# A change to a kernel

A Trainium2 kernel in raw Bass. Each change is traced through the code before it is run; then its result is given, and at the end why.

## The inputs

From the reference program:

~~~python
kernel_name = 'mk_recurrent_d1_jaxref_r4_f74a61'
~~~

The reference program's inputs, by name, type and shape:

~~~text
L0_attn_x: float32 [16, 512, 256]
L0_attn_W_down: float32 [256, 128]
L0_attn_b_down: float32 [128]
L0_attn_W_in: float32 [128, 512]
L0_attn_conv_w: float32 [256, 4]
L0_attn_conv_b: float32 [256]
L0_attn_W_x: float32 [256, 64]
L0_attn_W_dt: float32 [32, 256]
L0_attn_b_dt: float32 [256]
L0_attn_A_log: float32 [256, 16]
L0_attn_D_skip: float32 [256]
L0_attn_W_out: float32 [256, 128]
L0_attn_ln_g: float32 [128]
L0_attn_ln_b: float32 [128]
L0_attn_W_up: float32 [128, 256]
L0_attn_b_up: float32 [256]
L0_ffn_gate: float32 [256, 8]
L0_ffn_W1: float32 [8, 256, 512]
L0_ffn_b1: float32 [8, 512]
L0_ffn_W2: float32 [8, 512, 256]
L0_ffn_b2: float32 [8, 256]
~~~

## The kernel

This version passes the check below. Parts that the changes do not touch are left out, as marked.

~~~python
from contextlib import ExitStack
import concourse.bass as bass
from concourse import mybir
ALU = mybir.AluOpType
ACT = mybir.ActivationFunctionType
AX = mybir.AxisListType
F32 = mybir.dt.float32
BF16 = mybir.dt.bfloat16
I32 = mybir.dt.int32
U32 = mybir.dt.uint32
P = 128
NSEQ, L, D = 16, 512, 256
TT = L // P
KD = D // P
BD = 128
DIN = 256
NH = DIN // P
NST = 16
TAPS = 4
DTR = 32
E, HID = 8, 512
KH = HID // P
TOP_K = 2
EPS = 1e-5
PAIRS = NST // 2
TOKENS = NSEQ * L
UNIT = 8
NU = TOKENS // (UNIT * P)
RING = 4
ROW = D + 2
SLOTS = 512
ST = SLOTS // P
REGION = TOKENS + SLOTS
NO_TOKEN = float(1 << 20)
TILES = 3 * (NSEQ - 2)
assert TILES >= TOP_K * TOKENS // SLOTS + E
NT = TILES + 1
FRONT = ["V0", "V1", "Z0", "Z1", "X", "D0", "D1"]
FRONT_AT = {4: ["V0"], 5: ["V1"], 6: ["Z0", "Z1"], 9: ["X"], 11: ["D0", "D1"]}
BACK = ["M", "MT", "S0", "S1"]
BACK_AT = {5: ["M"], 7: ["MT"], 8: ["S0", "S1"]}
TILE_JOBS = ["h0", "h1", "h2", "h3", "T0", "T1", "o0", "o1"]
def tile_jobs(q, n):
    m = q * NST + n
    return [(x // 8, TILE_JOBS[x % 8]) for x in range(3 * m // 2, 3 * (m + 1) // 2)]
def build(nc, x, W_down, b_down, W_in, conv_w, conv_b, W_x, W_dt, b_dt, A_log, D_skip, W_out, ln_g, ln_b,
          W_up, b_up, gate, W1, b1, W2, b2, out, slots_dram, f_dram, s_dram):
    with ExitStack() as ctx:
        def sb(name, shape, dt=F32):
            return ctx.enter_context(nc.sbuf_tensor(name, shape, dt))
        def ps(name):
            return ctx.enter_context(nc.psum_tensor(name, [P, 512], F32))
        def sem(name):
            return ctx.enter_context(nc.semaphore(name))
# ... lines 55 to 77 left out
        before = sb("before", [P, P])
        ones = sb("ones", [P, P])
# ... lines 80 to 90 left out
        def part(*shape):
            nonlocal taken
            size = 1
            for k in shape:
                size *= k
            flat = shared[:, taken:taken + size]
            taken += size
            names = "abcd"[:len(shape)]
            if len(shape) == 1:
                return flat
            return flat.rearrange(f"p ({' '.join(names)}) -> p {' '.join(names)}",
                                  **{k: v for k, v in list(zip(names, shape))[1:]})
# ... lines 103 to 131 left out
        picked = sb("picked", [P, UNIT, E])
        weight = sb("weight", [P, UNIT, E])
        slot = sb("slot", [P, UNIT, E])
        is_hi = sb("is_hi", [P, UNIT, E])
        w_hi = sb("w_hi", [P, UNIT, E])
        w_lo = sb("w_lo", [P, UNIT, E])
        e_hi = sb("e_hi", [P, UNIT, E])
        small = sb("small", [P, 8, UNIT])
        slot_lo = sb("slot_lo", [P, RING, UNIT], U32)
        slot_hi = sb("slot_hi", [P, RING, UNIT], U32)
        next_slot = sb("next_slot", [P, E])
        iotas_i = sb("iotas_i", [P, 3 * E + 16 + NT], I32)
        iotas = sb("iotas", [P, 3 * E + 16 + NT])
        list_start = iotas[:, 0:E]
        token2 = iotas[:, E:2 * E]
        expert_no = iotas[:, 2 * E:3 * E]
        tile_marks = iotas[:, 3 * E:3 * E + 16]
        tile_no = iotas[:, 3 * E + 16:]
        counts = sb("counts", [P, E])
        tiles_in = sb("tiles_in", [P, E])
        tiles_end = sb("tiles_end", [P, E])
        over_mark = sb("over_mark", [P, E, 16])
        past = sb("past", [P, NT, E])
        tile_first = sb("tile_first", [P, NT])
        tile_row = sb("tile_row", [P, NT])
        xz = sb("xz", [P, 2, 2 * NH, L])
        xdbl = sb("xdbl", [64, L])
        bc = sb("bc", [96, 2, L], BF16)
        bc_rest = sb("bc_rest", [32, L])
        bc_mid = sb("bc_mid", [32, L], BF16)
        dt_v = sb("dt_v", [P, NH, L])
        dt_m = sb("dt_m", [P, NH, L])
        dt = sb("dt", [P, 2, NH, L])
        u_sb = sb("u_sb", [P, 2, NH, L])
        decay = sb("decay", [P, 2, NH, L])
        drive = sb("drive", [P, NH, L])
        state = sb("state", [P, 4, NH, L])
# ... lines 169 to 187 left out
        pM = ps("pM")
# ... lines 189 to 198 left out
        iotas_float = sem("iotas_float")
# ... lines 200 to 214 left out
        r_h_read = sem("r_h_read")
        r_step = sem("r_step")
        r_step2 = sem("r_step2")
        r_exp = sem("r_exp")
        r_mask = sem("r_mask")
        r_place = sem("r_place")
        r_place_read = sem("r_place_read")
# ... lines 222 to 291 left out
        def front_count(f, job):
            return f * len(FRONT) + FRONT.index(job) + 1
        def back_count(b, job):
            return b * len(BACK) + BACK.index(job) + 1
        def tile_pos(i, job):
            return 2 + i * len(TILE_JOBS) + TILE_JOBS.index(job) + 1
        def tile_of(k, q, t):
            return 6 * k + 3 * q + t, (q + t) % 2, 3 * k + (3 * q + t) // 2
        def later(s, n, back=4):
            return n >= back or not isinstance(s, int) or s > 0
# ... lines 302 to 306 left out
        def column(v, n):
            return v.rearrange("(c p) -> p c", p=P) if n > 1 else v.rearrange("(p c) -> p c", c=1)
# ... lines 309 to 331 left out
        def _(sp):
            def load_unit(u):
                if u >= RING:
                    sp.wait_ge(r_scattered[u % RING], 16 * 2 * UNIT * (u // RING))
                sp.dma_start(rows[u % RING][:, :, 0:D], x_units[u]).then_inc(x_loaded[u % RING], 16)
            def load_tile(i, buf):
                row = sp.value_load(tile_table[0:1, 0, bass.ds(i, 1)], min_val=0, max_val=E * REGION)
                e = sp.value_load(tile_table[0:1, 1, bass.ds(i, 1)], min_val=0, max_val=E - 1)
                sp.dma_start(slot_rows[buf], slots_dram[bass.ds(row, SLOTS), :].rearrange(
                    "(c p) w -> p c w", p=P)).then_inc(tile_loaded[buf], 16)
                sp.dma_start(w1[buf], W1[bass.ds(e, 1)].rearrange("o (k p) h -> p (o k) h", p=P)).then_inc(
                    tile_loaded[buf], 16)
                sp.dma_start(w2[buf], W2[bass.ds(e, 1)].rearrange("o (k p) d -> p (o k) d", p=P)).then_inc(
                    tile_loaded[buf], 16)
                sp.dma_start(b2_wide[buf], b2[bass.ds(e, 1)].rearrange("o d -> (o d)").partition_broadcast(P)).then_inc(
                    tile_loaded[buf], 16)
            def next_tile(i, buf):
                sp.wait_ge(y_ready, i - 1)
                load_tile(i, buf)
            def store_s(b):
                sp.wait_ge(s_ready, b + 1)
                sp.dma_start(s_seqs[b], s_out[:, :, :]).then_inc(s_stored, 16)
            def load_mix(d, buf):
                sp.dma_start(f_rows[buf], f_seqs[d]).then_inc(m_loaded[buf], 16)
                sp.dma_start(s_rows[buf], s_seqs[d]).then_inc(m_loaded[buf], 16)
                sp.dma_start(x_rows[buf], x_seqs[d]).then_inc(m_loaded[buf], 16)
            def store_mix(d, buf):
                sp.wait_ge(m_out, d + 1)
                sp.dma_start(out_seqs[d], o_rows[buf]).then_inc(m_stored[buf], 16)
# ... lines 361 to 378 left out
            for j in range(RING):
                sp.wait_ge(r_scattered[j], 16 * 2 * UNIT * (NU // RING))
            load_tile(0, 0)
            load_tile(1, 1)
# ... lines 383 to 411 left out
        def _(pe):
            mm = nc.tensor.matmul
            turn_banks = [pB[0], pB[1], pC, pY[0]]
            def turn_unit(u, j):
                pe.wait_ge(r_xn, u + 1)
                for k in range(KD):
                    for half in range(2):
                        bank = turn_banks[2 * k + half]
                        for c in range(4):
                            last = nc.tensor.transpose(bank[:, c * P:(c + 1) * P],
                                                       rows[j][:, 4 * half + c, k * P:(k + 1) * P], ident[:, :])
                        last.then_inc(r_turned, 1)
            def project_unit(u, j):
                pe.wait_ge(r_turn_read, 4 * u + 4)
                for c in range(UNIT):
                    for k in range(KD):
                        last = mm(pY[1][:, c * E:(c + 1) * E], xnT[j % 2][:, k, c * P:(c + 1) * P], w_gate[:, k, :],
                                  start=(k == 0), stop=(k == KD - 1))
                last.then_inc(r_logits, 1)
                for half in range(2):
                    for k in range(KD):
                        last = mm(pF[half][:, :], w_down[:, k, :], xnT[j % 2][:, k, half * L:(half + 1) * L],
                                  start=(k == 0), stop=(k == KD - 1))
                    last.then_inc(r_h, 1)
            def place_unit(u, j):
                pe.wait_ge(r_mask, u + 1)
                pe.wait_ge(r_h_read, 2 * u + 2)
                picks = mask[:, j % 2, :, :]
                mm(pM[:, 0:UNIT * E], before[:, :], picks.rearrange("p c e -> p (c e)"), start=True, stop=False,
                   skip_group_check=True)
                for c in range(UNIT):
                    if c < UNIT - 1:
                        mm(pM[:, (c + 1) * E:UNIT * E], ones[:, :],
                           picks[:, c, :].unsqueeze(1).broadcast_to([P, UNIT - 1 - c, E]),
                           start=False, stop=False, skip_group_check=True)
                    last = mm(pM[:, UNIT * E:(UNIT + 1) * E], ones[:, :], picks[:, c, :],
                              start=False, stop=(c == UNIT - 1), skip_group_check=True)
                last.then_inc(r_place, 1)
            def spread(s, q, n):
                g = s * NST + n
                if n == 0:
                    pe.wait_ge(split_step, 4 * (s + 1))
                    pe.wait_ge(bc_shifted, 2 * (s + 1))
                if later(s, n, 2):
                    pe.wait_ge(drive_ready, g - 1)
                mm(pB[n % 2][:, :], select[:, n, :], bc[:, q, :], start=True, stop=True).then_inc(b_wide_ready, 1)
                if later(s, n, 1):
                    pe.wait_ge(c_copied, g)
                mm(pC[:, :], select[:, NST + n, :], bc[:, q, :], start=True, stop=True).then_inc(c_wide_ready, 1)
            def add_up(s, pair):
                pe.wait_ge(paired, s * PAIRS + pair + 1)
                if pair == 0 and later(s, 0):
                    pe.wait_ge(y_read, s)
                for half in range(NH):
                    last = mm(pY[half][:, :], ident[:, :], state[:, 2 * pair % 4, half, :],
                              start=(pair == 0), stop=(pair == PAIRS - 1), skip_group_check=True)
                last.then_inc(summed, 1)
            def add_up_at(s, n, first=False):
                if n % 2 == 0 and (n >= 4 or not first):
                    add_up(s if n >= 4 else s - 1, (n - 4) // 2 % PAIRS)
            def front_job(f, q, job, back_done):
                if job != FRONT[0] or later(f, 0):
                    pe.wait_ge(front_drained, front_count(f, job) - 1)
                if back_done is not None:
                    pe.wait_ge(back_drained, back_done)
                i = int(job[1]) if len(job) > 1 else 0
                if job[0] == "V":
                    for t in range(TAPS):
                        last = mm(pM[:, :], w_conv[:, t, i * P:(i + 1) * P], h_all[:, f, t:t + L],
                                  start=(t == 0), stop=(t == TAPS - 1))
                elif job[0] == "Z":
                    last = mm(pM[:, :], w_in[:, DIN + i * P:DIN + (i + 1) * P], h_all[:, f, TAPS - 1:],
                              start=True, stop=True)
                elif job == "X":
                    pe.wait_ge(silu_done, f + 1)
                    for k in range(NH):
                        last = mm(pM[0:64, :], w_x[:, k, :], xz[:, q, k, :], start=(k == 0), stop=(k == NH - 1))
                else:
                    last = mm(pM[:, :], w_dt[32:64, i * P:(i + 1) * P], xdbl[32:64, :], start=True, stop=True)
                last.then_inc(front_filled, 1)
# ... lines 492 to 511 left out
            def turn_slots(buf):
                for k in range(KD):
                    for c in range(ST):
                        yield k, pF[k][:, c * P:(c + 1) * P], slot_rows[buf][:, c, k * P:(k + 1) * P]
            def expert_job(k, q, t, job):
# ... lines 517 to 535 left out
                else:
                    for c in range(2):
                        row_tile = 2 * part_no + c
                        for kk in range(KH):
                            last = mm(bank[:, c * D:(c + 1) * D], hT[buf][:, kk, row_tile * P:(row_tile + 1) * P],
                                      w2[buf][:, kk, :], start=(kk == 0), stop=(kk == KH - 1))
                last.then_inc(ffn_filled, 1)
            def sequence(s, q, k=None, first=False, last=False):
                f_done, b_done = (s + 1) * len(FRONT), None
                for n in range(NST):
                    spread(s, q, n)
                    add_up_at(s, n, first)
                    for job in [] if last else FRONT_AT.get(n, []):
                        front_job(s + 1, 1 - q, job, b_done)
                        f_done = front_count(s + 1, job)
                    for job in [] if first else BACK_AT.get(n, []):
                        back_job(s - 1, job, f_done)
                        b_done = back_count(s - 1, job)
                    if k is not None:
                        for t, job in tile_jobs(1 - q, n):
                            expert_job(k, 1 - q, t % 3, job)
            pe.wait_ge(dve_consts, 4)
            pe.wait_ge(taps_diag, TAPS * NH)
            for t in range(TAPS):
                for half in range(NH):
                    at = (t % 2) * DIN + half * P
                    last = mm(pF[t // 2][:, at:at + P], ones[:, :], tap_diag[:, t, half, :], start=True, stop=True)
                last.then_inc(taps_wide, 1)
            pe.wait_ge(lnb_wide, 1)
            pe.wait_ge(w_ready, n_small)
            mm(pM[:, 0:D], ln_b_wide[:, :], w_up[:, :], start=True, stop=True).then_inc(lnb_up, 1)
            pe.wait_ge(w_made, TAPS + 2)
            pe.wait_ge(consts_ready, n_consts)
            turn_unit(0, 0)
            project_unit(0, 0)
            def route_lap(lap, last=False):
                for j in range(RING):
                    u = lap * RING + j
                    if last and j == RING - 1:
                        place_unit(u, j)
                    else:
                        turn_unit(u + 1, (j + 1) % RING)
                        place_unit(u, j)
                        project_unit(u + 1, (j + 1) % RING)
            with pe.Fori(0, NU // RING - 1) as lap:
                route_lap(lap)
            route_lap(NU // RING - 1, last=True)
            pe.wait_ge(r_place_read, 2 * NU)
            pe.wait_ge(r_h_read, 2 * NU)
            for job in FRONT:
                front_job(0, 0, job, None)
            sequence(0, 0, first=True)
            pe.wait_ge(tile_loaded[0], 64)
            for k, dst, src in turn_slots(0):
                ins = nc.tensor.transpose(dst, src, ident[:, :])
                if dst is not None and k == 0:
                    last0 = ins
            last0.then_inc(ffn_filled, 1)
            ins.then_inc(ffn_filled, 1)
            with pe.Fori(0, NSEQ // 2 - 1) as k:
                sequence(2 * k + 1, 1, k)
                sequence(2 * k + 2, 0, k)
            sequence(NSEQ - 1, 1, last=True)
            add_up(NSEQ - 1, PAIRS - 2)
            add_up(NSEQ - 1, PAIRS - 1)
            for job in BACK:
                back_job(NSEQ - 1, job, NSEQ * len(FRONT))
        @block.scalar
        def _(act):
            act_fn, copy = nc.scalar.activation, nc.scalar.copy
            def rstd(count, step, stats, mv, log, dst):
                act.wait_ge(stats, 2 * count)
                act_fn(log, mv[:, :, 1], ACT.Ln, bias=eps_c[:, :]).then_inc(step, 1)
                act.wait_ge(step, 2 * count - 1)
                act_fn(dst, log, ACT.Exp, scale=-0.5).then_inc(step, 1)
            def unit_rstd(u):
                rstd(u + 1, r_rstd, r_stats, ln_mv, ln_log[:, :], ln_rstd[:, :])
            def drain_unit(u, j):
                for k in range(KD):
                    for half in range(2):
                        act.wait_ge(r_turned, 4 * u + 2 * k + half + 1)
                        copy(xnT[j % 2][:, k, half * L:(half + 1) * L], [pB[0], pB[1], pC, pY[0]][2 * k + half][:, :]
                             ).then_inc(r_turn_read, 1)
                for half in range(2):
                    act.wait_ge(r_h, 2 * u + half + 1)
                    act.sem_inc(act_passed, 1)
                    act_fn(h_all[:, 2 * u + half, TAPS - 1:], pF[half][:, :], ACT.Identity,
                           bias=b_down_c[:, :]).then_inc(r_h_read, 1)
            def unit_exp(u):
                act.wait_ge(r_step, 12 * u + 3)
                act_fn(lexp[:, :, :], lexp[:, :, :], ACT.Exp).then_inc(r_exp, 1)
            def c_copy(s, n):
                g = s * NST + n
                act.wait_ge(c_wide_ready, g + 1)
                if later(s, n, 2):
                    act.wait_ge(seen_ready, g - 1)
                copy(c_wide[:, n % 2, :], pC[:, :]).then_inc(c_copied, 1)
            def decays(s, q, n):
                g = s * NST + n
                if n == 0:
                    act.wait_ge(dt_ready, s + 1)
                if later(s, n, 2):
                    act.wait_ge(scanned, g - 1)
                for half in range(NH):
                    last = act_fn(decay[:, n % 2, half, 1:], dt[:, q, half, 1:], ACT.Exp,
                                  scale=a_neg[:, half, n:n + 1])
                last.then_inc(decay_ready, 1)
            def drain_slots(i, job, buf):
                part_no = int(job[1])
                act.wait_ge(ffn_filled, tile_pos(i - 1, job) if not isinstance(i, int) or i > 0 else part_no + 1)
                copy(slotT[buf][:, part_no, :], pF[part_no][:, :]).then_inc(ffn_free[part_no], 1)
            def expert_drain(k, q, t, job):
                i, buf, done = tile_of(k, q, t)
                part_no = int(job[1])
                if job[0] == "h":
                    at = TILE_JOBS.index(job)
                    act.wait_ge(ffn_filled, tile_pos(i, job))
                    if job == "h0":
                        act.wait_ge(b1_tile_ready, i + 1)
                    act_fn(hT[buf][:, part_no, :], pF[at % 2][:, :], ACT.Relu,
                           bias=b1_tile[:, buf, part_no:part_no + 1]).then_inc(ffn_free[at % 2], 1)
                elif job[0] == "T":
                    drain_slots(i + 1, job, 1 - buf)
# ... lines 659 to 672 left out
            def silu_front(f, q):
                act.wait_ge(front_drained, front_count(f, "Z1"))
                act_fn(xz[:, q, :, :], xz[:, q, :, :], ACT.Silu).then_inc(silu_done, 1)
            def shift_parts(f, q):
                act.wait_ge(split_step, 4 * (f + 1))
                copy(bc[32:64, q, :], bc_mid[:, :]).then_inc(bc_shifted, 1)
                copy(bc[64:96, q, :], bc_rest[:, :]).then_inc(bc_shifted, 1)
            def dt_exps(f, q):
                act.wait_ge(negabs_ready, f + 1)
                act_fn(u_sb[:, q, :, :], dt_m[:, :, :], ACT.Exp).then_inc(dt_exp, 1)
                act.wait_ge(dt_exp, f + 1)
                act_fn(dt[:, q, :, :], u_sb[:, q, :, :], ACT.Ln, bias=1.0).then_inc(dt_ln, 1)
            def back_copy(b, job):
                act.wait_ge(back_filled, back_count(b, job))
                src = pM[:, :].rearrange("p (c m) -> p c m", c=TT) if job == "M" else pM[:, :]
                copy(m_sb if job == "M" else mnT, src).then_inc(back_drained, 1)
            def front_step(f, q, n):
                for job in FRONT_AT.get(n, []):
                    front_drain(f, q, job)
                if n == 7:
                    silu_front(f, q)
                if n == 11:
                    shift_parts(f, q)
                if n == 12:
                    dt_exps(f, q)
            def back_step(b, n):
                if n == 5:
                    back_copy(b, "M")
                if n == 6:
                    rstd(b + 1, m_rstd_step, m_stats_step, m_mv, m_log[:, :], m_rstd[:, :])
                if n == 7:
                    back_copy(b, "MT")
            def sequence(s, q, k=None, first=False, last=False):
                for n in range(NST):
                    c_copy(s, n)
                    decays(s, q, n)
                    if not last:
                        front_step(s + 1, 1 - q, n)
                    if not first:
                        back_step(s - 1, n)
                    if k is not None:
                        for t, job in tile_jobs(1 - q, n):
                            expert_drain(k, 1 - q, t % 3, job)
            act.wait_ge(w_ready, n_small)
            act_fn(a_exp[:, :, :], a_log_c[:, :, :], ACT.Exp).then_inc(a_exp_ready, 1)
            act.wait_ge(a_exp_ready, 1)
            nc.scalar.mul(a_neg[:, :, :], a_exp[:, :, :], -1.0).then_inc(a_ready, 1)
            act.wait_ge(a_ready, 1)
            act.wait_ge(dve_consts, 4)
            unit_rstd(0)
            drain_unit(0, 0)
            def route_lap(lap, last=False):
                for j in range(RING):
                    u = lap * RING + j
                    if last and j == RING - 1:
                        unit_exp(u)
                    else:
                        unit_rstd(u + 1)
                        unit_exp(u)
                        drain_unit(u + 1, (j + 1) % RING)
            with act.Fori(0, NU // RING - 1) as lap:
                route_lap(lap)
            route_lap(NU // RING - 1, last=True)
            for n in range(NST):
                front_step(0, 0, n)
            sequence(0, 0, first=True)
            for job in ("T0", "T1"):
                drain_slots(0, job, 0)
            with act.Fori(0, NSEQ // 2 - 1) as k:
                sequence(2 * k + 1, 1, k)
                sequence(2 * k + 2, 0, k)
            sequence(NSEQ - 1, 1, last=True)
            for n in range(NST):
                back_step(NSEQ - 1, n)
            def silu_mix(d, buf):
                act.wait_ge(m_added, d + 1)
                act_fn(f_rows[buf][:, :, 0:D], f_rows[buf][:, :, 0:D], ACT.Silu).then_inc(m_silu, 1)
            with act.Fori(0, NSEQ // 2) as k:
                for buf in range(2):
                    silu_mix(2 * k + buf, buf)
        @block.vector
        def _(dve):
            tt, ts, stt = nc.vector.tensor_tensor, nc.vector.tensor_scalar, nc.vector.scalar_tensor_tensor
            reduce, vcopy = nc.vector.tensor_reduce, nc.vector.tensor_copy
            def statistics(count, step, n, src, stats, mv):
                for c in range(n):
                    last = nc.vector.bn_stats(stats[:, c, :], src(c))
                last.then_inc(step, 1)
                dve.wait_ge(step, 2 * count - 1)
                dve.sem_inc(dve_passed, 1)
                for c in range(n):
                    last = nc.vector.bn_aggr(mv[:, c, :], stats[:, c, :])
                last.then_inc(step, 1)
                dve.wait_ge(step, 2 * count)
            def normalise_unit(u, j, laps):
                dve.wait_ge(x_loaded[j], 16 * (laps + 1))
                statistics(u + 1, r_stats, UNIT, lambda c: rows[j][:, c, 0:D], ln_stats, ln_mv)
                dve.wait_ge(r_rstd, 2 * (u + 1))
                for c in range(UNIT):
                    last = ts(rows[j][:, c, 0:D], rows[j][:, c, 0:D], ln_mv[:, c, 0:1], ln_rstd[:, c:c + 1],
                              ALU.subtract, ALU.mult)
                last.then_inc(r_xn, 1)
            def wide(v):
                return v.unsqueeze(2).broadcast_to([P, UNIT, E])
            def route_unit(u, j):
                lmax, lsum, linv, psum_k, guarded, pinv, hi, both = (small[:, i, :] for i in range(8))
                count = 12 * u
                def step(ins):
                    nonlocal count
                    ins.then_inc(r_step, 1)
                    count = count + 1
                    dve.wait_ge(r_step, count)
                dve.wait_ge(r_logits, u + 1)
                step(vcopy(logits[:, :, :], pY[1][:, 0:UNIT * E].rearrange("p (c e) -> p c e", c=UNIT)))
                step(reduce(lmax, logits[:, :, :], AX.X, ALU.max))
                step(tt(lexp[:, :, :], logits[:, :, :], wide(lmax), ALU.subtract))
                dve.wait_ge(r_exp, u + 1)
                step(reduce(lsum, lexp[:, :, :], AX.X, ALU.add))
                step(nc.vector.reciprocal(linv, lsum))
                step(tt(prob[:, :, :], lexp[:, :, :], wide(linv), ALU.mult))
                rivals = prob[:, :, :].unsqueeze(2).broadcast_to([P, UNIT, E, E])
                own = prob[:, :, :].unsqueeze(3).broadcast_to([P, UNIT, E, E])
                tt(above, rivals, own, ALU.is_gt)
                step(tt(equal, rivals, own, ALU.is_equal))
                low = lower[:, :, :].rearrange("p i j -> p (i j)").unsqueeze(1).broadcast_to([P, UNIT, E * E])
                flat = "p c i j -> p c (i j)"
                step(tt(equal.rearrange(flat), equal.rearrange(flat), low, ALU.mult))
                step(tt(above, above, equal, ALU.add))
                step(reduce(rank[:, :, :], above, AX.X, ALU.add))
                ts(mask[:, j % 2, :, :], rank[:, :, :], float(TOP_K), None, ALU.is_lt).then_inc(r_mask, 1)
                dve.wait_ge(r_mask, u + 1)
                step(tt(picked[:, :, :], mask[:, j % 2, :, :], prob[:, :, :], ALU.mult))
                step(reduce(psum_k, picked[:, :, :], AX.X, ALU.add))
                count = 13 * u
                def step2(ins):
                    nonlocal count
                    ins.then_inc(r_step2, 1)
                    count = count + 1
                    dve.wait_ge(r_step2, count)
                step2(ts(guarded, psum_k, 1e-12, None, ALU.max))
                step2(nc.vector.reciprocal(pinv, guarded))
                tt(weight[:, :, :], picked[:, :, :], wide(pinv), ALU.mult)
                dve.wait_ge(r_place, u + 1)
                tt(slot[:, :, :], pM[:, 0:UNIT * E].rearrange("p (c e) -> p c e", c=UNIT),
                   next_slot[:, :].unsqueeze(1).broadcast_to([P, UNIT, E]), ALU.add).then_inc(r_place_read, 1)
                dve.wait_ge(r_place_read, 2 * u + 1)
                step2(tt(next_slot[:, :], pM[:, UNIT * E:(UNIT + 1) * E], next_slot[:, :], ALU.add))
                dve.sem_inc(r_place_read, 1)
                step2(tt(slot[:, :, :], slot[:, :, :], mask[:, j % 2, :, :], ALU.mult))
                reduce(both, slot[:, :, :], AX.X, ALU.add)
                step2(reduce(hi, slot[:, :, :], AX.X, ALU.max))
                tt(slot_lo[:, j, :], both, hi, ALU.subtract)
                vcopy(slot_hi[:, j, :], hi)
                step2(tt(is_hi[:, :, :], slot[:, :, :], wide(hi), ALU.is_equal))
                tt(e_hi[:, :, :], is_hi[:, :, :], expert_no.unsqueeze(1).broadcast_to([P, UNIT, E]), ALU.mult)
                step2(tt(w_hi[:, :, :], is_hi[:, :, :], weight[:, :, :], ALU.mult))
                step2(tt(w_lo[:, :, :], weight[:, :, :], w_hi[:, :, :], ALU.subtract))
                step2(vcopy(rows[j][:, :, D], token2))
                step2(ts(token2, token2, float(2 * UNIT * P), None, ALU.add))
                step2(reduce(rows[j][:, :, D + 1], e_hi[:, :, :], AX.X, ALU.add))
                step2(reduce(gate_hi[:, bass.ds(u * UNIT, UNIT)], w_hi[:, :, :], AX.X, ALU.add))
                step2(reduce(gate_lo[:, bass.ds(u * UNIT, UNIT)], w_lo[:, :, :], AX.X, ALU.add))
                dve.sem_inc(r_slots, 1)
            def make_table():
                count = 0
                def step(ins):
                    nonlocal count
                    ins.then_inc(table_step, 1)
                    count += 1
                    dve.wait_ge(table_step, count)
                def tiles_by(v):
                    return v.unsqueeze(1).broadcast_to([P, NT, E])
                step(tt(counts[:, :], next_slot[:, :], list_start, ALU.subtract))
                step(tt(over_mark[:, :, :], counts[:, :].unsqueeze(2).broadcast_to([P, E, 16]),
                        tile_marks.unsqueeze(1).broadcast_to([P, E, 16]), ALU.is_gt))
                step(reduce(tiles_in[:, :], over_mark[:, :, :], AX.X, ALU.add))
                step(nc.vector.tensor_tensor_scan(tiles_end[:, :], ones[:, 0:E], tiles_in[:, :], 0.0,
                                                  ALU.mult, ALU.add))
                step(tt(past[:, :, :], tile_no.unsqueeze(2).broadcast_to([P, NT, E]), tiles_by(tiles_end[:, :]),
                        ALU.is_ge))
                step(reduce(tile_expert[:, :], past[:, :, :], AX.X, ALU.add))
                step(tt(past[:, :, :], past[:, :, :], tiles_by(tiles_end[:, :]), ALU.mult))
                step(reduce(tile_first[:, :], past[:, :, :], AX.X, ALU.max))
                step(tt(tile_row[:, :], tile_no, tile_first[:, :], ALU.subtract))
# ... lines 857 to 863 left out
            def pair_up(s, pair):
                dve.wait_ge(seen_ready, s * NST + 2 * pair + 2)
                a = 2 * pair % 4
                tt(state[:, a, :, :], state[:, a, :, :], state[:, a + 1, :, :], ALU.add).then_inc(paired, 1)
            def pair_up_at(s, n, first=False):
                if n % 2 == 1 and (n >= 3 or not first):
                    pair_up(s if n >= 3 else s - 1, (n - 3) // 2 % PAIRS)
            def scan(s, q, n):
# ... lines 872 to 877 left out
                tt(drive[:, :, :], u_sb[:, q, :, :],
                   pB[n % 2][:, :].unsqueeze(1).broadcast_to([P, NH, L]), ALU.mult).then_inc(drive_ready, 1)
                dve.wait_ge(drive_ready, g + 1)
                dve.wait_ge(decay_ready, g + 1)
# ... lines 882 to 887 left out
                nc.vector.tensor_tensor_scan(state[:, n % 4, :, :].rearrange(flat),
                                             decay[:, n % 2, :, :].rearrange(flat),
                                             drive[:, :, :].rearrange(flat),
                                             0.0, ALU.mult, ALU.add).then_inc(scanned, 1)
            def pick_bias(i, buf):
                dve.wait_ge(b1_ready, 16)
                ts(expert_is[:, :], expert_no, tile_expert[:, bass.ds(i, 1)], None, ALU.is_equal).then_inc(b1_step, 1)
                dve.wait_ge(b1_step, 2 * i + 1)
                tt(b1_pick[:, :, :], b1_c[:, :, :].rearrange("p e c -> p c e"),
                   expert_is[:, :].unsqueeze(1).broadcast_to([P, KH, E]), ALU.mult).then_inc(b1_step, 1)
                dve.wait_ge(b1_step, 2 * i + 2)
                reduce(b1_tile[:, buf, :], b1_pick[:, :, :], AX.X, ALU.add).then_inc(b1_tile_ready, 1)
            def expert_drain(k, q, t, job):
                i, buf, done = tile_of(k, q, t)
# ... lines 902 to 906 left out
                if job == "o0":
# ... lines 908 to 911 left out
                    dve.wait_ge(index_step, i + 1)
                    tt(y_index[:, buf, :], slot_rows[buf][:, :, D], is_high[:, :], ALU.add).then_inc(index_ready, 1)
                dve.wait_ge(ffn_filled, tile_pos(i, job))
                tt(y_rows[buf][:, 2 * part_no:2 * part_no + 2, :], pF[at % 2][:, :].rearrange("p (c d) -> p c d", c=2),
                   b2_wide[buf].unsqueeze(1).broadcast_to([P, 2, D]), ALU.add).then_inc(ffn_free[at % 2], 1)
                if job == "o1":
                    dve.wait_ge(ffn_free[1], 1 + 4 * i + at // 2 + 1)
                    dve.wait_ge(ffn_free[0], 1 + 4 * i + at // 2 + 1)
                    dve.sem_inc(y_ready, 1)
            def front_step(f, q, n):
                if n == 12:
                    dve.wait_ge(front_drained, front_count(f, "D1"))
                    if later(f, 0):
                        dve.wait_ge(u_ready, f)
                    stt(dt_m[:, :, :], dt_v[:, :, :], -1.0, dt_v[:, :, :], ALU.mult, ALU.min).then_inc(
                        negabs_ready, 1)
                if n == 13:
                    dve.wait_ge(dt_exp, f + 1)
                    ts(dt_m[:, :, :], u_sb[:, q, :, :], 1.0, 1.0, ALU.add, ALU.subtract).then_inc(onep_ready, 1)
                if n == 14:
                    dve.wait_ge(dt_rest, 2 * (f + 1))
                    stt(dt[:, q, :, :], dt_v[:, :, :], 0.0, dt_m[:, :, :], ALU.max, ALU.add).then_inc(dt_ready, 1)
            def skip_term(b, qb):
                dve.wait_ge(summed, PAIRS * (b + 1))
                for half in range(NH):
                    last = stt(skip[:, half, :], xz[:, qb, half, :], d_skip_c[:, half:half + 1],
                               pY[half][:, :], ALU.mult, ALU.add)
                last.then_inc(y_read, 1)
            def back_step(b, n):
# ... lines 941 to 948 left out
                if n == 8:
                    dve.wait_ge(s_stored, 16 * (b + 1))
                    for j in range(2):
                        dve.wait_ge(back_filled, back_count(b, f"S{j}"))
                        tt(s_out[:, 2 * j:2 * j + 2, :], pM[:, :].rearrange("p (c d) -> p c d", c=2),
                           up_const[:, :].unsqueeze(1).broadcast_to([P, 2, D]), ALU.add).then_inc(back_drained, 1)
                    dve.wait_ge(back_drained, back_count(b, "S1"))
                    dve.sem_inc(s_ready, 1)
            def sequence(s, q, k=None, first=False, last=False):
                for n in range(NST):
                    pair_up_at(s, n, first)
                    if n == 3 and not first:
                        skip_term(s - 1, 1 - q)
                    scan(s, q, n)
                    if not last:
                        front_step(s + 1, 1 - q, n)
                    if not first:
                        back_step(s - 1, n)
                    if k is not None:
                        for t, job in tile_jobs(1 - q, n):
                            expert_drain(k, 1 - q, t % 3, job)
            nc.vector.memset(ones[:, :], 1.0).then_inc(dve_consts, 1)
            nc.vector.memset(eps_c[:, :], EPS).then_inc(dve_consts, 1)
            nc.vector.memset(h_all[:, :, 0:TAPS - 1], 0.0).then_inc(dve_consts, 1)
            nc.vector.memset(decay[:, :, :, 0:1], 0.0).then_inc(dve_consts, 1)
            dve.wait_ge(w_ready, n_small)
            dve.wait_ge(dve_consts, 4)
            dve.wait_ge(consts_ready, n_consts)
            vcopy(iotas[:, :], iotas_i[:, :]).then_inc(iotas_float, 1)
            for t in range(TAPS):
                for half in range(NH):
                    ts(tap_diag[:, t, half, :], ident[:, :], conv_w_c[:, half, t:t + 1], None, ALU.mult).then_inc(
                        taps_diag, 1)
            ts(ln_b_wide[:, :], ones[:, :], ln_b_c[:, :], None, ALU.mult).then_inc(lnb_wide, 1)
            for t in range(TAPS):
                dve.wait_ge(taps_wide, 2 * (t // 2) + 2)
                at = (t % 2) * DIN
                tt(w_conv[:, t, :], w_in[:, 0:DIN], pF[t // 2][:, at:at + DIN], ALU.mult).then_inc(w_made, 1)
            dve.wait_ge(lnb_up, 1)
            tt(up_const[:, :], up_const[:, :], pM[:, 0:D], ALU.add).then_inc(w_made, 1)
            ts(w_up_g[:, :], w_up[:, :], ln_g_c[:, :], None, ALU.mult).then_inc(w_made, 1)
            dve.wait_ge(w_made, TAPS + 2)
            dve.wait_ge(iotas_float, 1)
            vcopy(next_slot[:, :], list_start).then_inc(iotas_float, 1)
            nc.vector.memset(pad_rows, 0.0).then_inc(pads_made, 1)
            dve.wait_ge(pads_made, 1)
            nc.vector.memset(pad_rows[:, :, D], NO_TOKEN).then_inc(pads_made, 1)
            dve.wait_ge(iotas_float, 2)
            normalise_unit(0, 0, 0)
            def route_lap(lap, last=False):
                for j in range(RING):
                    u = lap * RING + j
                    if not last or j < RING - 1:
                        normalise_unit(u + 1, (j + 1) % RING, lap + (j + 1) // RING)
                    route_unit(u, j)
            with dve.Fori(0, NU // RING - 1) as lap:
                route_lap(lap)
            route_lap(NU // RING - 1, last=True)
            make_table()
            for n in range(NST):
                front_step(0, 0, n)
            sequence(0, 0, first=True)
            pick_bias(0, 0)
            with dve.Fori(0, NSEQ // 2 - 1) as k:
                sequence(2 * k + 1, 1, k)
                sequence(2 * k + 2, 0, k)
            sequence(NSEQ - 1, 1, last=True)
            pair_up(NSEQ - 1, PAIRS - 1)
            skip_term(NSEQ - 1, 1)
            for n in range(NST):
                back_step(NSEQ - 1, n)
            def mix(d, k, buf):
                dve.wait_ge(m_loaded[buf], 48 * (k + 1))
                both = f_rows[buf]
                for c in range(TT):
                    last = ts(both[:, c, 0:D], both[:, c, 0:D], gate_lo[:, bass.ds(d * TT + c, 1)], None, ALU.mult)
                last.then_inc(m_weighted, 1)
                dve.wait_ge(m_weighted, d + 1)
                for c in range(TT):
                    last = stt(both[:, c, 0:D], both[:, c, D:], gate_hi[:, bass.ds(d * TT + c, 1)], both[:, c, 0:D],
                               ALU.mult, ALU.add)
                last.then_inc(m_added, 1)
            def finish(d, k, buf, stored):
                if stored:
                    dve.wait_ge(m_stored[buf], 16 * k)
                dve.wait_ge(m_mixed, d + 1)
                tt(o_rows[buf], s_rows[buf], x_rows[buf], ALU.add).then_inc(m_out, 1)
            for buf in range(2):
                mix(buf, 0, buf)
# ... lines 1038 to 1043 left out
        def _(pool):
            tt, copy = nc.gpsimd.tensor_tensor, nc.gpsimd.tensor_copy
            def scatter_unit(u, j):
                pool.wait_ge(r_slots, u + 1)
                pool.sem_inc(pool_passed, 1)
                for c in range(UNIT):
                    for index in (slot_lo, slot_hi):
                        nc.gpsimd.indirect_dma_start(
                            slots_dram, bass.IndirectOffsetOnAxis(ap=index[:, j, c:c + 1], axis=0),
                            rows[j][:, c, :], None).then_inc(r_scattered[j], 16)
            def scatter_tile(k, q, t):
                i, buf, done = tile_of(k, q, t)
                pool.wait_ge(index_ready, i + 1)
                pool.wait_ge(y_ready, i + 1)
                pool.sem_inc(pool_passed, 1)
                for c in range(ST):
                    nc.gpsimd.indirect_dma_start(
                        f_dram, bass.IndirectOffsetOnAxis(ap=y_index[:, buf, c:c + 1], axis=0),
                        y_rows[buf][:, c, :], None, bounds_check=2 * TOKENS - 1,
                        oob_is_err=False).then_inc(y_scattered[buf], 16)
            def see(s, n):
                g = s * NST + n
                pool.wait_ge(scanned, g + 1)
                pool.wait_ge(c_copied, g + 1)
                tt(state[:, n % 4, :, :], state[:, n % 4, :, :],
                   c_wide[:, n % 2, :].unsqueeze(1).broadcast_to([P, NH, L]), ALU.mult).then_inc(seen_ready, 1)
            def front_step(f, q, n):
                if n == 10:
# ... lines 1072 to 1074 left out
                    pool.wait_ge(split_step, 4 * f + 1)
                    tt(bc_rest[:, :], xdbl[0:32, :], bc[0:32, q, :], ALU.subtract).then_inc(split_step, 1)
                    pool.wait_ge(split_step, 4 * f + 2)
                    pool.sem_inc(pool_passed, 1)
                    copy(bc_mid[:, :], bc_rest[:, :]).then_inc(split_step, 1)
                    pool.wait_ge(split_step, 4 * f + 3)
                    tt(bc_rest[:, :], bc_rest[:, :], bc_mid[:, :], ALU.subtract).then_inc(split_step, 1)
                if n == 13:
                    pool.wait_ge(onep_ready, f + 1)
                    tt(dt_m[:, :, :], u_sb[:, q, :, :], dt_m[:, :, :], ALU.subtract).then_inc(dt_rest, 1)
                    pool.wait_ge(dt_rest, 2 * f + 1)
                    pool.wait_ge(dt_ln, f + 1)
                    tt(dt_m[:, :, :], dt_m[:, :, :], dt[:, q, :, :], ALU.add).then_inc(dt_rest, 1)
                if n == 14:
                    pool.wait_ge(dt_ready, f + 1)
                    pool.wait_ge(silu_done, f + 1)
                    tt(u_sb[:, q, :, :], dt[:, q, :, :], xz[:, q, 0:NH, :], ALU.mult).then_inc(u_ready, 1)
            def gate_y(b, qb):
                pool.wait_ge(y_read, b + 1)
                tt(skip[:, :, :], skip[:, :, :], xz[:, qb, NH:, :], ALU.mult).then_inc(gated, 1)
            def sequence(s, q, k=None, first=False, last=False):
                for n in range(NST):
                    if n == 3 and not first:
                        gate_y(s - 1, 1 - q)
                    see(s, n)
                    if not last:
                        front_step(s + 1, 1 - q, n)
                    if k is not None:
                        for t, job in tile_jobs(1 - q, n):
                            if job == "o1":
                                scatter_tile(k, 1 - q, t % 3)
            nc.gpsimd.memset(ident[:, :], 0.0).then_inc(pool_memset, 1)
            nc.gpsimd.memset(before[:, :], 1.0).then_inc(pool_memset, 1)
            nc.gpsimd.memset(select[:, :, :], 0.0).then_inc(pool_memset, 1)
            nc.gpsimd.memset(lower[:, :, :], 1.0).then_inc(pool_memset, 1)
# ... lines 1110 to 1145 left out
            def mix(d, buf):
                pool.wait_ge(m_silu, d + 1)
                tt(s_rows[buf], s_rows[buf], f_rows[buf][:, :, 0:D], ALU.mult).then_inc(m_mixed, 1)
            with pool.Fori(0, NSEQ // 2) as k:
                for buf in range(2):
                    mix(2 * k + buf, buf)
_INS = ["L0_attn_x", "L0_attn_W_down", "L0_attn_b_down", "L0_attn_W_in", "L0_attn_conv_w", "L0_attn_conv_b",
# ... lines 1153 to 1155 left out
def kernel(**inputs):
# ... lines 1157 to 1162 left out
    for name in _INS:
        a = _np.ascontiguousarray(inputs[name])
        arrays[f"in_{name}_dram"] = a
        args.append(nc.dram_tensor(f"in_{name}_dram", a.shape, _mybir.dt.from_np(a.dtype), kind="ExternalInput").ap())
    args.append(nc.dram_tensor("out_0_dram", (NSEQ, L, D), _mybir.dt.from_np(_np.dtype("float32")),
                               kind="ExternalOutput").ap())
    f32 = _mybir.dt.from_np(_np.dtype("float32"))
    args.append(nc.dram_tensor("slots_dram", (E * REGION + SLOTS, ROW), f32).ap())
    args.append(nc.dram_tensor("f_dram", (TOP_K * TOKENS, D), f32).ap())
    args.append(nc.dram_tensor("s_dram", (TOKENS, D), f32).ap())
# ... lines 1173 to 1176 left out
~~~

## The check

Each version is built for the chip and then run in the instruction-level simulator with its race detector on. The run must end, and the outputs must be finite and agree with the reference within bounds. A version can fail by a data race, a semaphore race, a deadlock, NaN or inf, wrong values, a read of memory that it has not written, or a refusal by the build. The simulator fills memory that was never written with NaN and refuses most reads of bytes that still belong to an earlier tile.

## Change 1, to the kernel above

~~~diff
--- before.py
+++ after.py
@@ -147,6 +147,8 @@
         expert_no = iotas[:, 2 * E:3 * E]
         tile_marks = iotas[:, 3 * E:3 * E + 16]
         tile_no = iotas[:, 3 * E + 16:]
+        tile_ends = sb("tile_ends", [P, E, UNIT])
+        restart = sb("restart", [P, E, UNIT])
         counts = sb("counts", [P, E])
         tiles_in = sb("tiles_in", [P, E])
         tiles_end = sb("tiles_end", [P, E])
@@ -428,6 +430,8 @@
                         last = mm(pY[1][:, c * E:(c + 1) * E], xnT[j % 2][:, k, c * P:(c + 1) * P], w_gate[:, k, :],
                                   start=(k == 0), stop=(k == KD - 1))
                 last.then_inc(r_logits, 1)
+                if not isinstance(u, int) or u > 0:
+                    pe.wait_ge(r_h_read, 2 * u)
                 for half in range(2):
                     for k in range(KD):
                         last = mm(pF[half][:, :], w_down[:, k, :], xnT[j % 2][:, k, half * L:(half + 1) * L],
@@ -435,18 +439,10 @@
                     last.then_inc(r_h, 1)
             def place_unit(u, j):
                 pe.wait_ge(r_mask, u + 1)
-                pe.wait_ge(r_h_read, 2 * u + 2)
                 picks = mask[:, j % 2, :, :]
-                mm(pM[:, 0:UNIT * E], before[:, :], picks.rearrange("p c e -> p (c e)"), start=True, stop=False,
-                   skip_group_check=True)
-                for c in range(UNIT):
-                    if c < UNIT - 1:
-                        mm(pM[:, (c + 1) * E:UNIT * E], ones[:, :],
-                           picks[:, c, :].unsqueeze(1).broadcast_to([P, UNIT - 1 - c, E]),
-                           start=False, stop=False, skip_group_check=True)
-                    last = mm(pM[:, UNIT * E:(UNIT + 1) * E], ones[:, :], picks[:, c, :],
-                              start=False, stop=(c == UNIT - 1), skip_group_check=True)
-                last.then_inc(r_place, 1)
+                mm(pM[:, 0:UNIT * E], before[:, :], picks.rearrange("p c e -> p (c e)"), start=True, stop=True)
+                mm(pM[:, UNIT * E:2 * UNIT * E], ones[:, :], picks.rearrange("p c e -> p e c"),
+                   start=True, stop=True).then_inc(r_place, 1)
             def spread(s, q, n):
                 g = s * NST + n
                 if n == 0:
@@ -571,16 +567,14 @@
             def route_lap(lap, last=False):
                 for j in range(RING):
                     u = lap * RING + j
-                    if last and j == RING - 1:
-                        place_unit(u, j)
-                    else:
+                    place_unit(u, j)
+                    if not last or j < RING - 1:
                         turn_unit(u + 1, (j + 1) % RING)
-                        place_unit(u, j)
                         project_unit(u + 1, (j + 1) % RING)
             with pe.Fori(0, NU // RING - 1) as lap:
                 route_lap(lap)
             route_lap(NU // RING - 1, last=True)
-            pe.wait_ge(r_place_read, 2 * NU)
+            pe.wait_ge(r_place_read, NU)
             pe.wait_ge(r_h_read, 2 * NU)
             for job in FRONT:
                 front_job(0, 0, job, None)
@@ -724,11 +718,9 @@
             def route_lap(lap, last=False):
                 for j in range(RING):
                     u = lap * RING + j
-                    if last and j == RING - 1:
-                        unit_exp(u)
-                    else:
+                    unit_exp(u)
+                    if not last or j < RING - 1:
                         unit_rstd(u + 1)
-                        unit_exp(u)
                         drain_unit(u + 1, (j + 1) % RING)
             with act.Fori(0, NU // RING - 1) as lap:
                 route_lap(lap)
@@ -764,9 +756,10 @@
                     last = nc.vector.bn_aggr(mv[:, c, :], stats[:, c, :])
                 last.then_inc(step, 1)
                 dve.wait_ge(step, 2 * count)
-            def normalise_unit(u, j, laps):
+            def measure_unit(u, j, laps):
                 dve.wait_ge(x_loaded[j], 16 * (laps + 1))
                 statistics(u + 1, r_stats, UNIT, lambda c: rows[j][:, c, 0:D], ln_stats, ln_mv)
+            def normalise_unit(u, j):
                 dve.wait_ge(r_rstd, 2 * (u + 1))
                 for c in range(UNIT):
                     last = ts(rows[j][:, c, 0:D], rows[j][:, c, 0:D], ln_mv[:, c, 0:1], ln_rstd[:, c:c + 1],
@@ -774,8 +767,8 @@
                 last.then_inc(r_xn, 1)
             def wide(v):
                 return v.unsqueeze(2).broadcast_to([P, UNIT, E])
-            def route_unit(u, j):
-                lmax, lsum, linv, psum_k, guarded, pinv, hi, both = (small[:, i, :] for i in range(8))
+            lmax, lsum, linv, psum_k, guarded, pinv, hi, both = (small[:, i, :] for i in range(8))
+            def choose_unit(u, j):
                 count = 12 * u
                 def step(ins):
                     nonlocal count
@@ -803,7 +796,8 @@
                 dve.wait_ge(r_mask, u + 1)
                 step(tt(picked[:, :, :], mask[:, j % 2, :, :], prob[:, :, :], ALU.mult))
                 step(reduce(psum_k, picked[:, :, :], AX.X, ALU.add))
-                count = 13 * u
+            def weigh_unit(u, j):
+                count = 15 * u
                 def step2(ins):
                     nonlocal count
                     ins.then_inc(r_step2, 1)
@@ -813,11 +807,17 @@
                 step2(nc.vector.reciprocal(pinv, guarded))
                 tt(weight[:, :, :], picked[:, :, :], wide(pinv), ALU.mult)
                 dve.wait_ge(r_place, u + 1)
-                tt(slot[:, :, :], pM[:, 0:UNIT * E].rearrange("p (c e) -> p c e", c=UNIT),
-                   next_slot[:, :].unsqueeze(1).broadcast_to([P, UNIT, E]), ALU.add).then_inc(r_place_read, 1)
-                dve.wait_ge(r_place_read, 2 * u + 1)
-                step2(tt(next_slot[:, :], pM[:, UNIT * E:(UNIT + 1) * E], next_slot[:, :], ALU.add))
-                dve.sem_inc(r_place_read, 1)
+                of_tile = pM[:, UNIT * E:2 * UNIT * E]
+                step2(nc.vector.tensor_tensor_scan(tile_ends[:, :, :].rearrange("p e c -> p (e c)"),
+                                                   restart[:, :, :].rearrange("p e c -> p (e c)"),
+                                                   of_tile, 0.0, ALU.mult, ALU.add))
+                step2(tt(tile_ends[:, :, :], tile_ends[:, :, :],
+                         next_slot[:, :].unsqueeze(2).broadcast_to([P, E, UNIT]), ALU.add))
+                vcopy(next_slot[:, :], tile_ends[:, :, UNIT - 1])
+                step2(tt(slot[:, :, :], pM[:, 0:UNIT * E].rearrange("p (c e) -> p c e", c=UNIT),
+                         tile_ends[:, :, :].rearrange("p e c -> p c e"), ALU.add))
+                tt(slot[:, :, :], slot[:, :, :], of_tile.rearrange("p (e c) -> p c e", c=UNIT), ALU.subtract).then_inc(r_place_read, 1)
+                dve.wait_ge(r_place_read, u + 1)
                 step2(tt(slot[:, :, :], slot[:, :, :], mask[:, j % 2, :, :], ALU.mult))
                 reduce(both, slot[:, :, :], AX.X, ALU.add)
                 step2(reduce(hi, slot[:, :, :], AX.X, ALU.max))
@@ -990,17 +990,25 @@
             dve.wait_ge(w_made, TAPS + 2)
             dve.wait_ge(iotas_float, 1)
             vcopy(next_slot[:, :], list_start).then_inc(iotas_float, 1)
+            nc.vector.memset(restart[:, :, :], 1.0).then_inc(iotas_float, 1)
+            dve.wait_ge(iotas_float, 3)
+            nc.vector.memset(restart[:, :, 0:1], 0.0).then_inc(iotas_float, 1)
             nc.vector.memset(pad_rows, 0.0).then_inc(pads_made, 1)
             dve.wait_ge(pads_made, 1)
             nc.vector.memset(pad_rows[:, :, D], NO_TOKEN).then_inc(pads_made, 1)
-            dve.wait_ge(iotas_float, 2)
-            normalise_unit(0, 0, 0)
+            dve.wait_ge(iotas_float, 4)
+            measure_unit(0, 0, 0)
+            normalise_unit(0, 0)
             def route_lap(lap, last=False):
                 for j in range(RING):
                     u = lap * RING + j
-                    if not last or j < RING - 1:
-                        normalise_unit(u + 1, (j + 1) % RING, lap + (j + 1) // RING)
-                    route_unit(u, j)
+                    there_is_next = not last or j < RING - 1
+                    if there_is_next:
+                        measure_unit(u + 1, (j + 1) % RING, lap + (j + 1) // RING)
+                    choose_unit(u, j)
+                    if there_is_next:
+                        normalise_unit(u + 1, (j + 1) % RING)
+                    weigh_unit(u, j)
             with dve.Fori(0, NU // RING - 1) as lap:
                 route_lap(lap)
             route_lap(NU // RING - 1, last=True)
~~~

### Trace

1. The diff in order.
   - Allocation: new `tile_ends` and `restart`, each `[P, E, UNIT]` F32.
   - `project_unit`: new `wait_ge(r_h_read, 2 * u)` before the writes of `pF`.
   - `place_unit`: drops `wait_ge(r_h_read, 2 * u + 2)`. The 16 matmuls into `pM` become two, at columns 0:64 and 64:128.
   - PE `route_lap`: `place_unit(u)` now precedes `turn_unit(u + 1)`. The final wait on `r_place_read` goes from `2 * NU` to `NU`.
   - ACT `route_lap`: `unit_exp(u)` now precedes `unit_rstd(u + 1)`.
   - DVE: `normalise_unit` splits into measure and normalise, `route_unit` into choose and weigh. The `step2` base is `15 * u`. A segmented scan over `pM` replaces the chained matmuls.
   - DVE setup: two memsets of `restart`, with `iotas_float` going to 4. The lap becomes measure(u+1), choose(u), normalise(u+1), weigh(u).

2. Space and first writes. The growth is 2 × 64 × 4 = 512 bytes per partition; the total cannot be formed from the printed lines. `restart` is set to 1.0 (`iotas_float` 3), the queue waits for 3, then column 0 of each expert is set to 0.0 (4), and DVE waits for 4 before unit 0. Both memsets have landed before the first scan. `tile_ends` is written by the scan before anything reads it. The earlier wait of `iotas_float` at 1 on this queue still means the iota copy, since nothing else printed that raises it has been issued by then.

3. Do the two matmuls give the right numbers? The first leaves in column c*8+e the picks of expert e in tile c on earlier partitions. The second has `picks.rearrange("p c e -> p e c")` as moving operand, so column 64+e*8+c holds the whole count of tile c. Its `start=True` clears the written bits of the whole bank but not the data, as the Trainium skill's page on PSUM states. The first group is already finished at `stop=True` and nothing accumulates on it later. 128 columns of fp32 fit one bank, and the moving operand is a plain strided SBUF pattern with partitions in dim 0. Values and legality hold.

4. The scan. Operand order matches `tiles_end`: state = data0 * state + data1. At flat position e*8+0 `restart` is 0, so each expert starts afresh; at c=7 it holds the sum of 8 tiles. Adding `next_slot` over c gives inclusive ends. Then slot = before part + end − own count, which is `next_slot` + earlier tiles + earlier partitions, the old formula. `tile_ends[:, :, UNIT - 1]` becomes the new `next_slot`, the same total as before. Slots stay below E*REGION = 69632, exact in fp32. Each of the three instructions that read `pM` has one PSUM tensor input, the other being SBUF, so the limit of one PSUM input is kept.

5. Same-engine hazards in weigh. The Trainium skill's page on VectorE warns that a same-engine read-after-write needs a semaphore. Scan → wait → add → wait → `vcopy(next_slot, ...)` and slot add → wait → subtract with `r_place_read` → wait → mask multiply. Every dependent pair has a wait. The copy to `next_slot` carries no increment. Is it read before it lands? Its next reader is the following unit's `tile_ends` add, or `make_table` after unit 7. The queue is strict FIFO and dozens of waited DVE instructions lie between. It overwrites `next_slot` only after the waited add has read it. This closes.

6. Counts. `step2` calls: guarded 1, pinv 2, scan 3, add 4, slot 5, mask 6, hi 7, is_hi 8, w_hi 9, w_lo 10, token copy 11, token2 12, column D+1 13, gate_hi 14, gate_lo 15. That equals `15 * u`: unit 0 ends at 15, unit 3 starts at 45, unit 7 ends at 120. `step` calls in choose: copy, lmax, subtract, lsum, linv, prob, equal, low, above, rank, picked, psum_k = 12, and `unit_exp` still waits for 12u+3. `r_place_read` rises by 1 per unit, with waits u+1, ending at 8 = NU; PE's final wait is met. The later `front_job` write of `pM` therefore follows every routing read.

7. Does PE overwrite `pM` while DVE still reads it? `place_unit(u+1)` needs `r_mask` at u+2, raised in choose(u+1), after weigh(u) has waited for `r_place_read` u+1, whose instruction is the last reader. For unit 0 → 1 that is 1 before `r_mask` 2. The first use follows `w_made` at TAPS+2, which covers the `up_const` read of `pM`. No collision.

8. Removed wait. The old `r_h_read` 2u+2 in place(u) guarded `pF` before project(u+1). The new wait in project(u+1) is 2(u+1), the same value directly before the write. Unit 0 skips it: `pF` was last read for `w_conv`, covered by `w_made`. Logits in `pY[1]`: project(u+1) follows place(u), whose `r_mask` u+1 follows the waited logits copy. Turn banks: project(u) has already waited for `r_turn_read` 4u+4 before turn(u+1). Can drain(u+1) overwrite `xnT` while project(u-1) reads it? It waits for `r_turned` of u+1, and matmuls complete in program order on PE, so those reads are over.

9. Statistics buffers. measure(u+1) rewrites `ln_mv` read by ACT for unit u; normalise(u) has waited for `r_rstd` 2(u+1) first. DVE's own reads in normalise(0), directly before measure(1), precede a waited `bn_stats` before `bn_aggr` writes. ACT rewrites `ln_rstd` for u+1 only after `r_stats` 2(u+2), behind normalise(u) on the FIFO. Between measure(u+1) and normalise(u+1), choose(u) touches neither buffer.

10. Deadlock by hand. For u=0: DVE measures 0, ACT rstd 0, DVE normalises 0, PE turns 0, ACT drains, PE projects 0. DVE measures 1 and starts choose(0) on `r_logits` 1; ACT reaches exp(0) at `r_step` 3; choose finishes with `r_mask` 1. PE places 0; ACT rstd(1) already has `r_stats` 4; DVE normalises 1 and enters weigh(0) with `r_place` 1 coming. PE turns 1 on `r_xn` 2. Unit 3→4 crosses into the last lap: `x_loaded[0]` at 32 needs the unit 0 scatters (`r_slots` 1), long raised. At u=7 there is no next unit on any of the three engines, by the same condition. No cycle appears.

11. Semaphore ambiguity. `r_mask` u+2 cannot come before PE passes u+1, since weigh(u) needs `r_place`. `r_place` u+2 needs `r_mask` u+2. `r_h_read` cannot exceed 2u before project(u) raises `r_h`. Each counter has one incrementing engine.

12. Weighing. No printed line yields a fault. The riskiest new access is the scan and subtract reading `pM[:, 64:128]` against the next `place_unit`; it is closed by `dve.wait_ge(r_place_read, u + 1)` ahead of the next `r_mask`. The remaining doubt is the unformed space total and possible uses in unprinted lines. The forecast is a pass.

Verdict before the run: it passes the check (chance of passing: 90 in 100).

### Result

The version passed the check.

## Why change 1 passed

A near version failed with a data race:

~~~text
RaceCondition: Single-core race (core 0)
READ(small) without proper synchronization with prior op WRITE(small) which is DVE instruction #148, but this READ is only synchronized with DVE instructions through #139.
Prior Instruction I-3600 : DVE TensorScalarPtr out=[dt.float32@small_set+32:[[64, 128], [1, 8]]] in=[dt.float32@small_set+24:[[64, 128], [1, 8]], 0.000000000001] op0=AluOpType.max reverse0=False op1=AluOpType.bypass reverse1=False apply_transpose=False is_tensor_scalar_addr=False is_scalar_tensor_tensor=False is_tensor_tensor_scan=False negate_second_output=False  update:S[r_step2]++1
[cut]
~~~

From that version to this one:

~~~diff
--- before.py
+++ after.py
@@ -798,5 +798,5 @@
                 step(reduce(psum_k, picked[:, :, :], AX.X, ALU.add))
             def weigh_unit(u, j):
-                count = 14 * u
+                count = 15 * u
                 def step2(ins):
                     nonlocal count
~~~

The easiest place to break is the `step2` counter. The change replaces one counted call, the old `next_slot` add, with three: the scan, the `tile_ends` add and the slot add. The calls per unit go from 13 to 15. Every wait inside `step2` is absolute, so the base must equal the increments made by earlier units. `count = 15 * u` does that: unit 1 starts at 15 and its first wait is for 16, which only its own `guarded` instruction can supply.

The near version had `count = 14 * u`. Unit 0 still ends at 15, but unit 1 starts at 14 and waits for 15 after issuing `guarded`, so that wait is already met. The message names the write as the `max` from `small` offset 24 (`psum_k`) to offset 32 (`guarded`) with `update:S[r_step2]++1`. It does not print the reader; that is likely `reciprocal(pinv, guarded)`, the next call.

The deciding rule is in the code and the message: a wait protects a read only if the increments made before the producer cannot already meet it. The Trainium skill's page on VectorE adds that a same-engine read-after-write is not made safe by the pipeline drain. The kernel before the change was protected by `count = 13 * u` with 13 calls.

The new reads of `pM` end before the next placement through `dve.wait_ge(r_place_read, u + 1)`.

On a chip. No chip run of this version is shown, and a pass in the simulator leaves that open.

The trace in hindsight. The forecast was right. Step 6 decided it: it lists 15 `step2` calls against `15 * u`, and recounting gives the same 15, with unit 7 ending at 120. Step 5 checks that dependent pairs have waits, and step 6 makes those waits mean what they should.

Step 5 is false in one count: "dozens of waited DVE instructions lie between" does not hold for `make_table`. After the last `vcopy(next_slot, ...)` there are 12: the slot add, the subtract and ten further `step2` calls. The ordering still holds.

The pass settles, for the simulator and build, the doubts in step 12 about space and unprinted uses.

To carry over. When calls are added to or removed from a helper that waits on an absolute running count, recount the increments per trip and compare them with the base multiplier. Check the second trip first, because the first is right with any multiplier.
